# A change to a kernel

A Trainium2 kernel in raw Bass. Each change is traced through the code before it is run; then its result is given, and at the end why.

## The inputs

The reference program's inputs, by name, type and shape:

~~~text
x: float32 [6250, 256]
src: int32 [200000]
dst: int32 [200000]
L0_gnn_W: float32 [512, 256]
L0_gnn_b: float32 [256]
L0_mix_Wqkv: float32 [256, 768]
L0_mix_Wout: float32 [256, 256]
L0_mix_gamma: float32 [256]
L0_ffn_router_w: float32 [8, 256]
L0_ffn_w1: float32 [8, 256, 256]
L0_ffn_b1: float32 [8, 256]
L0_ffn_w2: float32 [8, 256, 256]
L0_ffn_b2: float32 [8, 256]
~~~

## The kernel

This version passes the check below. Parts that the changes do not touch are left out, as marked.

~~~python
from collections import namedtuple
from contextlib import ExitStack
import concourse.bass as bass
from concourse import mybir
F32 = mybir.dt.float32
F16 = mybir.dt.float16
I32 = mybir.dt.int32
U32 = mybir.dt.uint32
ALU = mybir.AluOpType
ACT = mybir.ActivationFunctionType
AX = mybir.AxisListType
P = 128
NODES = 6250
EDGES = 200000
D = 256
KC = D // P
HEADS = 8
DH = D // HEADS
EXPERTS = 8
# ... lines 20 to 24 left out
BLOCKS = -(-NODES // P)
# ... lines 26 to 28 left out
TILES = BLOCKS * P * EDGES_PER_NODE // P
EDGE_TILES = -(-EDGES // P)
TILE_NODES = P // EDGES_PER_NODE
SETS = 12
GROUP_TILES, GROUP_SPAN = 2, 11
SET_GROUPS = P // GROUP_SPAN
SET_TILES = SET_GROUPS * GROUP_TILES
SET_ROWS = SET_GROUPS * GROUP_SPAN
DENSE_TILES = SETS * SET_TILES
GROUPS_IN_ALL = SETS * SET_GROUPS
KEYS = BLOCKS * GROUP_SPAN
KEY_COLS = KEYS + KEYS % 2
HALF_HI = (range(0, BLOCKS // 2), range(BLOCKS // 2, BLOCKS))
HALF_KEYS = [slice(h.start * GROUP_SPAN, h.stop * GROUP_SPAN) for h in HALF_HI]
BUILD_BUFS = 3
DOH_RING = 8
DOH_BATCH = 4
# ... lines 46 to 51 stand in the diff
SET_NODES = SET_TILES * TILE_NODES
SET_BACK = (P - SET_NODES) // 2
FAR_ZONES = TILES // ZONE_TILES
SUM_COLS = NODES_PAD + P
CHUNK = 7
CHUNKS = BLOCKS // CHUNK
GROUP_CHUNKS = (range(0, 1), range(1, 3), range(3, 5), range(5, 7))
GROUPS = len(GROUP_CHUNKS)
GROUP_MOST = 2 * CHUNK
# ... lines 61 to 75 stand in the diff
C_COLS = 640
WEIGHT_LOADS = 10
Q_LINKS, SPLIT_LINKS = 3, 1
HEAD_LINKS = 32
ROUTE_LINKS, PICK_LINKS = 9, 7
# ... lines 81 to 87 stand in the diff
Build = namedtuple("Build", "set group")
Mult = namedtuple("Mult", "set chunk")
Finish = namedtuple("Finish", "set")
def zone_start(z):
    return TILE_NODES * (DENSE_TILES + z * ZONE_TILES) - ZONE_BACK
def set_start(s):
# ... lines 94 to 99 stand in the diff
    pieces = []
    for s in range(SETS):
        for g in range(SET_GROUPS):
            pieces.append((BUILD_COST, Build(s, g)))
            if g == 2 and s:
# ... lines 105 to 108 left out
def plan_b():
    units, pieces, given, spent, tile = [], dense_pieces(), 0.0, 0.0, 0
    for kind, tiles, budget in (("b1", B1_TILES, B1_DENSE), ("b2", B2_TILES, B2_DENSE)):
        for k in range(BLOCKS):
            given += budget
            now = []
            while pieces and spent < given:
# ... lines 116 to 120 left out
    assert not pieces
    return units, tile
UNITS, B_TILES = plan_b()
B1_UNITS, B2_UNITS = UNITS[:BLOCKS], UNITS[BLOCKS:]
HEAD0_PARTS = [range(B_TILES + sum(HEAD0_TILES[:n]), B_TILES + sum(HEAD0_TILES[:n + 1])) for n in range(3)]
# ... lines 126 to 132 stand in the diff
assert STEPS[-1][2].stop == GATHER_TILES
TILE_CALLS = [u.tiles for u in UNITS] + HEAD0_PARTS + [tiles for _, _, tiles in STEPS]
GROUP_LASTS = sorted({t[-1] for t in TILE_CALLS if len(t)} | set(range(ZONE_TILES - 1, GATHER_TILES, ZONE_TILES)))
GROUP_OF_TILE = [n for n, (a, b) in enumerate(zip([-1] + GROUP_LASTS, GROUP_LASTS)) for _ in range(b - a)]
assert len(GROUP_OF_TILE) == GATHER_TILES
def groups_through(tile):
    return GROUP_OF_TILE[tile] + 1
def dense_uses(pieces):
    return [("set", p.set) for p in pieces if isinstance(p, Finish)]
def use_order():
    order = ["base", "place", "flag"]
    for u in B1_UNITS:
        order += [("xn", u.block), *dense_uses(u.before), *dense_uses(u.after)]
        order += [("zone", z) for z in zone_ends(u.tiles)]
    order += ["k_col", "k_row"]
    for u in B2_UNITS:
        order += [*dense_uses(u.before), *dense_uses(u.after)] + [("zone", z) for z in zone_ends(u.tiles)]
    order += [("zone", z) for z in zone_ends(HEAD0_PARTS[0])] + [("q", 0), "context"]
    order += [("zone", z) for part in HEAD0_PARTS[1:] for z in zone_ends(part)] + [("tokens", 0)]
    for m, e, tiles in STEPS:
# ... lines 153 to 160 left out
        order += [("zone", z) for z in zone_ends(tiles)]
# ... lines 162 to 164 left out
USE = {name: n for n, name in enumerate(use_order())}
# ... lines 166 to 170 left out
def stand_alone(engine, passed):
    engine.sem_inc(passed, 1)
def gps_kernel(nc, x, src, dst, gnn_w, gnn_b, wqkv, wout, gamma, router_wt, w1, b1t, w2, b2, consts, out):
    with ExitStack() as ctx:
        def sb(name, cols, dt=F32, rows=P):
            return ctx.enter_context(nc.sbuf_tensor("sb_" + name, [rows, cols], dt))
        def bank(name):
            return ctx.enter_context(nc.psum_tensor("ps_" + name, [P, 512], F32))
        def sem(name):
            return ctx.enter_context(nc.semaphore(name))
# ... lines 181 to 184 left out
        turned = bank("turned")
# ... lines 186 to 195 left out
        iota_e = cst[:, C_IOTA:C_IOTA + EXPERTS]
        iota_w = cst[:, C_IOTA:C_IOTA + P]
        iota16 = sb("iota16", P, F16)
        iota_key = sb("iota_key", KEY_COLS, F16)
        shifted16 = sb("shifted16", 3 * P, F16)
        ones = sb("ones", P)
# ... lines 202 to 204 left out
        w_out = sb("w_out", KC * D)
        w_mix = sb("w_mix", KC * D)
        bias_row = sb("bias_row", D)
        gamma_row = sb("gamma_row", D)
        router = sb("router", KC * EXPERTS)
# ... lines 210 to 216 stand in the diff
        idx_now = sb("idx_now", ZONE_TILES, I32)
        rel = sb("rel", 2 * TILES, F16)
        lo_pairs = sb("lo_pairs", 2 * DENSE_TILES, F16)
        far_now = sb("far_now", ZONE_TILES)
        adj = sb("adjacency", BLOCKS * SET_ROWS + 1, F16)
        sums = sb("sums", KC * SUM_COLS)
        zone_deg = sb("zone_deg", ZONES, F16)
        set_deg = sb("set_deg", SETS, F16)
        far_deg = sb("far_deg", BLOCKS)
        zone_sb = [sb("zone_sb0", D + 1), sb("zone_sb1", D + 1)]
# ... lines 227 to 232 stand in the diff
        flag = sb("flag", 2, I32, rows=2)
        rstd = sb("rstd", BLOCKS)
        shift = sb("shift", BLOCKS)
        arena = sb("arena", BLOCKS * (2 * D + 2) // 2)
# ... lines 237 to 243 stand in the diff
        lo_pairs3 = lo_pairs[:, :].rearrange("p (t two) -> p t two", two=2)
        adj3 = adj[:, 0:BLOCKS * SET_ROWS].rearrange("p (h c) -> p h c", c=SET_ROWS)
        sums3 = sums[:, :].rearrange("p (k c) -> p k c", k=KC)
        w_kv3 = w_kv[:, :].rearrange("p (k c) -> p k c", k=KC)
        w_aq3 = w_aq[:, :].rearrange("p (k c) -> p k c", k=KC)
# ... lines 249 to 252 left out
        turned3 = turned[:, 0:D].rearrange("p (k c) -> p k c", k=KC)
        xn_all = sums[:, 0:BLOCKS * D].rearrange("p (b d) -> p b d", d=D)
        rows16 = arena[:, :].bitcast(F16).rearrange("p (b c) -> p b c", c=2 * D + 2)
        WE = EXPERTS * KC * D
        w1_sb = arena[:, 0:WE].rearrange("p (e k h) -> p e k h", e=EXPERTS, k=KC)
        w2_sb = arena[:, WE:2 * WE].rearrange("p (e k h) -> p e k h", e=EXPERTS, k=KC)
        def buf(tensor, n, first=0):
# ... lines 260 to 288 left out
        rel_wide = stage[:, 14 * D - TILES:14 * D]
        key_number = stage[:, 5 * D:5 * D + KEY_COLS]
        dist = key_onehot[:, :].bitcast(F32)[:, 0:TILES]
# ... lines 292 to 311 left out
        inv_norms = small[:, 120:122]
        h2 = small[:, 122:124]
        st6b = small[:, 124:130]
        mvb = small[:, 130:132]
        var_b = small[:, 132:133]
        inv_b = small[:, 133:134]
        h_b = small[:, 134:135]
        logits = small[:, 136:144]
        top8 = small[:, 144:152]
        pick1 = small[:, 152:160]
        rest = small[:, 160:168]
        top8b = small[:, 168:176]
        pick2 = small[:, 176:184]
        gap = small[:, 184:185]
        tanh_gap = small[:, 185:186]
        route1 = small[:, 186:187]
# ... lines 328 to 333 stand in the diff
        const_landed, dst_landed, idx_landed = sem("const_landed"), sem("dst_landed"), sem("idx_landed")
        x_landed = [sem(f"x_landed{c}") for c in range(CHUNKS)]
        weights_landed = sem("weights_landed")
        experts_landed = [sem(f"expert_landed{e}") for e in range(EXPERTS)]
# ... lines 338 to 340 left out
        place_row_made = sem("place_row_made")
# ... lines 342 to 346 left out
        edge_chain, dist_made, rel_made = sem("edge_chain"), sem("dist_made"), sem("rel_made")
        landed = [sem(f"gather_landed{r}") for r in range(RING)]
        groups_used = sem("groups_used")
        onehot_made = sem("onehot_made")
# ... lines 351 to 357 stand in the diff
        pre_idx, pre_landed = sem("pre_idx"), sem("pre_landed")
        pre_chain, pre_onehots, pre_summed = sem("pre_chain"), sem("pre_onehots"), sem("pre_summed")
        pre_copied, pre_turned, pre_added = sem("pre_copied"), sem("pre_turned"), sem("pre_added")
        xb_landed = [sem("xb_landed0"), sem("xb_landed1")]
# ... lines 362 to 390 left out
        def zone_bank(z):
            return zone_sum[0] if z < MAIN_ZONE else zone_sum[(z - MAIN_ZONE + 1) % 2]
        @block.sync
        def _(sp):
            x_rows = x.rearrange("(b p) d -> p b d", p=P)
            sp.dma_start(far.bitcast(I32), dst).then_inc(dst_landed, 16)
            for c in range(CHUNKS):
                sp.dma_start(xn_all[:, c * CHUNK:(c + 1) * CHUNK, :],
                             x_rows[:, c * CHUNK:(c + 1) * CHUNK, :]).then_inc(x_landed[c], 16)
            sp.dma_start(cst[:, :], consts).then_inc(const_landed, 16)
            sp.dma_start(idx[:, :], src).then_inc(idx_landed, 16)
# ... lines 402 to 438 left out
            def load_kv(b):
                n, rows = b % KV_BUFS, rows_of(b)
                keys = kv_dram[b * P:b * P + rows, 0:D]
                values = kv_dram[b * P:b * P + rows, D:2 * D].rearrange("p (k c) -> p k c", k=KC)
                sp.dma_start(k_b[n][0:rows], keys).then_inc(k_landed[n], 16)
                sp.dma_start(v_b[n][0:rows, :, 0:P], values).then_inc(k_landed[n], 16)
# ... lines 445 to 465 left out
            for b in range(BLOCKS):
# ... lines 467 to 471 left out
                sp.wait_ge(expert_added, (b + 1) * EXPERTS)
# ... lines 473 to 477 left out
        def _(pool):
            ends = P * SET_TILES
            pool.iota(rel_wide[:, 0:DENSE_TILES].bitcast(I32), [[SET_NODES, SETS], [0, SET_TILES]],
                      base=set_start(0), channel_multiplier=0)
            full = (TILES - DENSE_TILES) // ZONE_TILES
            done = DENSE_TILES + full * ZONE_TILES
            pool.iota(rel_wide[:, DENSE_TILES:done].bitcast(I32), [[ZONE_NODES, full], [0, ZONE_TILES]],
                      base=zone_start(0), channel_multiplier=0)
            if done < TILES:
# ... lines 487 to 494 stand in the diff
            pool.tensor_tensor(
                place_row.rearrange("p (g c) -> p g c", c=GROUP_SPAN),
                rel_wide[0:1, 0:DENSE_TILES:GROUP_TILES].unsqueeze(2).to_broadcast([1, GROUPS_IN_ALL, GROUP_SPAN]),
                row_float.unsqueeze(1).to_broadcast([1, GROUPS_IN_ALL, GROUP_SPAN]),
                ALU.add).then_inc(place_row_made, 1)
# ... lines 500 to 502 left out
            def gather(tile_idx, place, signal):
                pool.indirect_dma_start(ring3[:, place, 0:2 * D], None, table,
                                        bass.IndirectOffsetOnAxis(tile_idx, 0)).then_inc(signal, 16)
            pool.wait_ge(flag_made, 1)
            some_far = pool.value_load(flag[0:1, 0:1], min_val=0, max_val=P * NODES_PAD)
            with pool.If(some_far > 0):
                with pool.Fori(0, FAR_ZONES) as z:
                    pool.wait_ge(pre_summed, z * BLOCKS + 1)
                    pool.tensor_copy(idx_now[:, :],
                                     idx[:, bass.ds(z * ZONE_TILES, ZONE_TILES)]).then_inc(pre_idx, 1)
                    pool.wait_ge(pre_idx, z + 1)
                    stand_alone(pool, passed)
                    for j in range(ZONE_TILES):
                        gather(idx_now[:, j:j + 1], j, pre_landed)
                pool.wait_ge(pre_summed, FAR_ZONES * BLOCKS + 1)
            for j in range(GATHER_TILES):
                if j >= RING and (j == RING or groups_through(j - RING) > groups_through(j - RING - 1)):
                    pool.wait_ge(groups_used, groups_through(j - RING))
# ... lines 521 to 556 stand in the diff
                        build_group(p.set * SET_GROUPS + p.group)
                    elif isinstance(p, Mult):
                        multiply(p.set, p.chunk)
                    else:
                        place_set(p.set)
            def build_group(g):
                pe.wait_ge(dense_onehots, g * GROUP_TILES // DOH_BATCH + 1)
                for h in (0, 1):
# ... lines 565 to 567 left out
                    for n in range(GROUP_TILES):
                        place = (g * GROUP_TILES + n) % DOH_RING
                        mm = pe.matmul(build[q % BUILD_BUFS][:, 0:keys.stop - keys.start], lo_onehot3[:, place, :],
                                       key_onehot3[:, place, keys], start=n == 0, stop=n == GROUP_TILES - 1,
                                       skip_group_check=True)
                    mm.then_inc(half_built, 1)
            def multiply(s, chunk):
# ... lines 575 to 577 left out
                for h in chunk:
                    pe.matmul(set_sum[0:SET_ROWS, 0:D], adj3[:, h, :], rows16[:, h, 0:D], start=h == 0, stop=False,
                              skip_group_check=True)
                    mm = pe.matmul(set_sum[0:SET_ROWS, 0:D + 1], adj3[:, h, :], rows16[:, h, D:2 * D + 1],
                                   start=False, stop=h == BLOCKS - 1, skip_group_check=True)
                if chunk.stop == BLOCKS:
                    mm.then_inc(set_summed, 1)
            def place_set(s):
# ... lines 586 to 599 stand in the diff
            for s in range(SETS):
                mm = pe.matmul(turned[0:SET_ROWS, 2 * P + s:2 * P + s + 1],
                               place_row[:, s * SET_ROWS:(s + 1) * SET_ROWS], ones[0:1, 0:1],
                               start=True, stop=True, skip_group_check=True)
            mm.then_inc(turn_filled, 1)
            pe.wait_ge(far_reduced, 1)
            pe.wait_ge(turn_read, USE["flag"])
            pe.matmul(turned[0:1, 0:1], far_max, ones[:, 0:1], start=True, stop=True).then_inc(turn_filled, 1)
            pe.wait_ge(flag_made, 1)
            some_far = pe.value_load(flag[0:1, 0:1], min_val=0, max_val=P * NODES_PAD)
            with pe.If(some_far > 0):
                with pe.Fori(0, FAR_ZONES) as z:
                    pe.wait_ge(pre_landed, (z + 1) * (16 * ZONE_TILES))
                    stand_alone(pe, passed)
                    with pe.Fori(0, BLOCKS) as w:
                        n = z * BLOCKS + w
                        pe.wait_ge(pre_onehots, n + 1)
                        for j in range(ZONE_TILES):
                            oh, rows = onehot3[:, j, :], ring3[:, j, :]
                            pe.matmul(zone_sum[0][:, 0:D], oh, rows[:, 0:D], start=j == 0, stop=False,
                                      skip_group_check=True)
                            mm = pe.matmul(zone_sum[0][:, 0:D + 1], oh, rows[:, D:2 * D + 1], start=False,
                                           stop=j == ZONE_TILES - 1, skip_group_check=True)
                        mm.then_inc(pre_summed, 1)
# ... lines 624 to 630 left out
            def keys_values(b):
                pe.wait_ge(turn_read, USE["xn", b] + 1)
                wait(pe, kv_copied, b - 1)
                for c in range(KC):
                    mm = pe.matmul(kv_bank[b % 2][:, :], halves(xnt_b[b % 2])[:, c, :], w_kv3[:, c, :],
                                   start=c == 0, stop=c == KC - 1)
                mm.then_inc(kv_filled, 1)
            for u in B1_UNITS:
                pe.wait_ge(xn_copied, u.block + 1)
                turn(("xn", u.block), xn_b).then_inc(turn_filled, 1)
# ... lines 641 to 646 left out
            turn("k_col", k_max).then_inc(turn_filled, 1)
# ... lines 648 to 650 left out
            pe.matmul(hidden[0][:, :], zeros[:, 0:P], zeros[:, 0:1].to_broadcast([P, 512]), start=True, stop=False,
                      skip_group_check=True)
            def add_context(b):
                n, rows = b % KV_BUFS, rows_of(b)
                pe.wait_ge(k_exped, b + 1)
                for c in range(KC):
                    mm = pe.matmul(context[c], k_b[n][0:rows, c * P:(c + 1) * P], v_b[n][0:rows, c, :],
# ... lines 658 to 665 left out
            def project(b):
                pe.wait_ge(xnt_landed[b % 2], b // 2 * 16 + 16)
                wait(pe, proj_read, 2 * b)
                for c in range(KC):
                    mm = pe.matmul(proj[:, :], halves(xnt[b % 2])[:, c, :], w_aq3[:, c, :],
                                   start=c == 0, stop=c == KC - 1)
                mm.then_inc(proj_filled, 1)
            def turn_q(b):
# ... lines 674 to 682 left out
                for n, (start, degrees) in enumerate(parts):
                    move = start - b * P
                    mm = pe.matmul(turned[:, D:D + 1], shifted16[:, P - move:2 * P - move], degrees,
                                   start=n == 0, stop=n == len(parts) - 1, skip_group_check=True)
                mm.then_inc(turn_filled, 1)
            def mix(b):
# ... lines 689 to 693 left out
                for c in range(KC):
                    mm = pe.matmul(proj[:, D:2 * D], halves(q_turned[:, 0:D])[:, c, :], w_mix3[:, c, :],
# ... lines 696 to 700 left out
            def route(b):
                pe.wait_ge(turn_read, USE["logits", b])
                for c in range(KC):
                    mm = pe.matmul(turned[:, 0:EXPERTS], halves(tokens_t[b % 2])[:, c, :], router3[:, c, :],
# ... lines 705 to 710 left out
            def add_b2(b):
                pe.wait_ge(turn_read, USE["bias", b])
                pe.matmul(turned[:, 0:D], combine_t, b2_row[:, :], start=True, stop=True,
                          skip_group_check=True).then_inc(turn_filled, 1)
            def up(b, e):
# ... lines 716 to 718 left out
                for j in range(KC):
                    for c in range(KC):
                        mm = pe.matmul(hidden[e % 2][:, j * P:(j + 1) * P],
# ... lines 722 to 724 left out
            def down(n):
# ... lines 726 to 728 left out
                for c in range(KC):
                    mm = pe.matmul(expert[e % 2][:, 0:D], halves(act_h[e % len(act_h)])[:, c, :], w2_sb[:, e, c, :],
# ... lines 731 to 741 left out
            for c in range(KC):
                mm = pe.matmul(proj[:, c * D:(c + 1) * D], halves(ctx_t)[:, c, :], w_out3[:, c, :],
# ... lines 744 to 777 left out
        def _(act):
            def clear_sums(n):
                act.wait_ge(lo_made, n + 1)
                last = n == len(PIECES) - 1
                cols = sums[:, PIECES[n].start * D:KC * SUM_COLS if last else PIECES[n].stop * D]
                act.activation(cols, zeros[:, 0:1].to_broadcast([P, cols.shape[1]]),
                               ACT.Copy).then_inc(sums_cleared, 1)
            for g in range(GROUPS):
                act.wait_ge(rstd_made, g + 1)
                for n in PIECES_OF[g]:
                    for b in PIECES[n]:
                        xb = xn_all[:, b, :]
                        ins = act.activation(xb, xb, ACT.Identity, bias=shift[:, b:b + 1], scale=rstd[:, b:b + 1])
                    ins.then_inc(xn_made, 1)
                    if n < HI_ON_VECTOR:
                        act.wait_ge(xn_made, n + 1)
                        act.activation(rows16[:, PIECES[n].start:PIECES[n].stop, 0:D],
                                       xn_all[:, PIECES[n].start:PIECES[n].stop, :], ACT.Copy).then_inc(hi_made, 1)
# ... lines 796 to 799 left out
            with act.If(some_far > 0):
                with act.Fori(0, FAR_ZONES * BLOCKS) as n:
                    act.wait_ge(pre_summed, n + 2)
                    act.wait_ge(pre_added, n + 1)
                    act.activation(zone_sb[0][:, :], zone_sum[0][:, 0:D + 1], ACT.Copy).then_inc(pre_copied, 1)
                act.wait_ge(pre_added, FAR_ZONES * BLOCKS + 1)
            def copy_zones(tiles):
# ... lines 807 to 813 stand in the diff
                        for h in (0, 1):
                            q = (p.set * SET_GROUPS + p.group) * 2 + h
                            act.wait_ge(half_built, q + 1)
                            to = adj3[:, HALF_HI[h].start:HALF_HI[h].stop,
                                      p.group * GROUP_SPAN:(p.group + 1) * GROUP_SPAN]
                            keys = HALF_KEYS[h].stop - HALF_KEYS[h].start
                            act.activation(to, build[q % BUILD_BUFS][:, 0:keys].rearrange(
                                "p (h c) -> p h c", c=GROUP_SPAN), ACT.Copy).then_inc(half_evicted, 1)
                    elif isinstance(p, Mult) and p.chunk.stop == BLOCKS:
                        act.wait_ge(set_summed, p.set + 1)
                        if p.set:
                            act.wait_ge(turn_filled, USE["set", p.set - 1] + 1)
                        act.activation(set_sb[0:SET_ROWS, :], set_sum[0:SET_ROWS, 0:D + 1],
                                       ACT.Copy).then_inc(set_copied, 1)
# ... lines 828 to 832 left out
            for u in B1_UNITS:
                b = u.block
                act.wait_ge(turn_filled, USE["xn", b] + 1)
                wait(act, xnt_stored[b % 2], b // 2 * 16)
                act.activation(xnt_b[b % 2], turned[:, 0:D], ACT.Copy).then_inc(turn_read, 1)
# ... lines 838 to 843 left out
                act.activation(kv_b[b % 2], kv_bank[b % 2][:, :], ACT.Copy).then_inc(kv_copied, 1)
                copy_zones(u.tiles)
                dense(u.after)
            def exp_keys(b):
                n, rows = b % KV_BUFS, rows_of(b)
                act.wait_ge(k_shifted, b + 1)
                act.activation(k_b[n][0:rows], k_b[n][0:rows], ACT.Exp).then_inc(k_exped, 1)
# ... lines 851 to 860 left out
            def copy_q(b):
                act.wait_ge(turn_filled, USE["q", b] + 1)
# ... lines 863 to 866 left out
            def gelu(b, e):
                act.wait_ge(hidden_filled, b * EXPERTS + e + 1)
                act.wait_ge(expert_filled, b * EXPERTS + e + 1)
                for j in range(KC):
                    ins = act.activation(halves(act_h[e % len(act_h)])[:, j, :], hidden[e % 2][:, j * P:(j + 1) * P],
# ... lines 872 to 898 left out
        def _(dve):
# ... lines 900 to 919 left out
            def rsqrt_scaled(chain, v, z, h, bits, meanwhile=None):
# ... lines 921 to 923 left out
                cols = [slice(n, n + 1) for n in range(v.shape[1])]
                for three in (3.0, 3.0 * 2 ** 2, 3.0 * 16 ** 2):
                    for n in cols:
                        ins = dve.scalar_tensor_tensor(out=h[:, n], in0=z[:, n], scalar=v[:, n], in1=z[:, n],
                                                       op0=ALU.mult, op1=ALU.mult)
                    chain.link(ins, meanwhile)
                    for n in cols:
                        ins = dve.scalar_tensor_tensor(out=z[:, n], in0=h[:, n], scalar=-three, in1=z[:, n],
# ... lines 932 to 937 left out
            dve.memset(ring3[:, 0:PLACE_SLOT, 2 * D:2 * D + 1], 1.0).then_inc(cleared, 1)
            dve.memset(dist[:, FULL_TILES:TILES], 0.0).then_inc(dist_made, 1)
# ... lines 940 to 943 left out
            dve.scalar_tensor_tensor(out=rel_wide, in0=dst_i, scalar=-REACH, in1=rel_wide.bitcast(I32), op0=ALU.add,
                                     op1=ALU.subtract).then_inc(far_chain, 1)
            dve.wait_ge(far_chain, 1)
            dve.wait_ge(dist_made, 1)
            for rows, tiles in ((slice(0, P), slice(0, FULL_TILES)),
                                (slice(0, LAST_EDGES), slice(FULL_TILES, FULL_TILES + 1))):
                ins = dve.scalar_tensor_tensor(out=dist[rows, tiles], in0=rel_wide[rows, tiles], scalar=-1.0,
                                               in1=rel_wide[rows, tiles], op0=ALU.mult, op1=ALU.max)
            ins.then_inc(dist_made, 1)
            def take_stats(g):
                blocks = [b for c in GROUP_CHUNKS[g] for b in range(c * CHUNK, (c + 1) * CHUNK)]
                for n, b in enumerate(blocks):
                    if b % CHUNK == 0:
                        dve.wait_ge(x_landed[b // CHUNK], 16)
                    ins = dve.bn_stats(stats[g % 2][:, 6 * n:6 * n + 6], xn_all[:, b, :])
                    if b == blocks[-1]:
                        ins.then_inc(stats_made, 1)
                    yield
            def measure_groups():
                by_group = (P, GROUPS_IN_ALL, GROUP_TILES)
                dve.wait_ge(turn_filled, USE["base"] + 1)
                dve.scalar_tensor_tensor(
# ... lines 966 to 972 stand in the diff
            def join_distances():
                dve.wait_ge(turn_filled, USE["place"] + 1)
# ... lines 975 to 988 stand in the diff
                                  ALU.mult).then_inc(edge_chain, 1)
                yield
                dve.wait_ge(const_landed, 16)
                dve.tensor_copy(iota16[:, :], iota_w)
                yield
            def make_lo(n):
                piece = slice(PIECES[n].start, PIECES[n].stop)
                dve.wait_ge(hi_made, n + 1)
                dve.tensor_tensor(rows16[:, piece, D:2 * D], xn_all[:, piece, :], rows16[:, piece, 0:D],
                                  ALU.subtract).then_inc(lo_made, 1)
# ... lines 999 to 1002 left out
            for g in range(GROUPS):
# ... lines 1004 to 1008 left out
                for n in range(many):
                    ins = dve.bn_aggr(mean_var[:, n, :], stats[g % 2][:, 6 * n:6 * n + 6])
# ... lines 1011 to 1014 left out
                dve.scalar_tensor_tensor(out=shift[:, own], in0=mean_var[:, 0:many, 0], scalar=-1.0, in1=rstd[:, own],
                                         op0=ALU.mult, op1=ALU.mult).then_inc(rstd_made, 1)
# ... lines 1017 to 1027 left out
            dve.wait_ge(turn_filled, USE["flag"] + 1)
            dve.tensor_copy(flag[0:1, 0:1], turned[0:1, 0:1]).then_inc(turn_read, 1)
            dve.wait_ge(turn_read, USE["flag"] + 1)
# ... lines 1031 to 1034 left out
            with dve.If(some_far > 0):
                dve.wait_ge(sums_cleared, len(PIECES))
                dve.tensor_scalar(dist, dist, REACH, None, ALU.is_gt).then_inc(far_chain, 1)
                dve.wait_ge(far_chain, 2)
                dve.scalar_tensor_tensor(out=far, in0=dst_i, scalar=1.0, in1=dist, op0=ALU.add,
                                         op1=ALU.mult).then_inc(far_chain, 1)
                dve.wait_ge(far_chain, 3)
                with dve.Fori(0, FAR_ZONES) as z:
                    dve.tensor_scalar(far_now[:, :], far[:, bass.ds(z * ZONE_TILES, ZONE_TILES)], -1.0, None,
                                      ALU.add).then_inc(pre_chain, 1)
                    with dve.Fori(0, BLOCKS) as w:
# ... lines 1046 to 1048 left out
                        for j in range(ZONE_TILES):
                            ins = make_onehot(j, far_now[:, j:j + 1])
                        ins.then_inc(pre_onehots, 1)
                        dve.wait_ge(pre_onehots, n + 1)
                        dve.tensor_scalar(far_now[:, :], far_now[:, :], -float(P), None,
                                          ALU.add).then_inc(pre_chain, 1)
                        dve.wait_ge(pre_turned, n + 1)
                        window = sums3[:, :, bass.ds(w * P + ZONE_BACK, P)]
                        dve.tensor_tensor(window, turned3, window, ALU.add)
                        dve.tensor_tensor(far_deg[:, bass.ds(w, 1)], zone_sb[0][:, D:D + 1],
                                          far_deg[:, bass.ds(w, 1)], ALU.add).then_inc(pre_added, 1)
                        dve.wait_ge(pre_added, n + 2)
                    dve.wait_ge(pre_chain, z * (BLOCKS + 1) + BLOCKS + 1)
            dve.tensor_scalar(rel_pairs, rel_wide.unsqueeze(2).to_broadcast([P, TILES, 2]), REACH, None,
                              ALU.add).then_inc(rel_made, 1)
            dve.wait_ge(turn_filled, USE["place"] + 1)
            dve.memset(ring3[:, PLACE_SLOT:RING, 2 * D:2 * D + 1], 1.0).then_inc(cleared, 1)
            dve.tensor_copy(shifted16[:, :], cst[:, 0:3 * P])
            dve.wait_ge(rel_made, 1)
            def compare(to, numbers, pairs, cols):
                tiles = to.shape[1]
                return dve.tensor_tensor(
                    to.rearrange("p t (c two) -> p t c two", two=2),
# ... lines 1072 to 1093 stand in the diff
            dve.tensor_tensor(group_rel, group_out, group_rel, ALU.add).then_inc(edge_chain, 1)
            dve.wait_ge(edge_chain, 2)
            dve.tensor_copy(lo_pairs3, src_lo.bitcast(I32).unsqueeze(2).to_broadcast([P, DENSE_TILES, 2]))
            dve.scalar_tensor_tensor(out=src_hi, in0=src_hi.bitcast(I32), scalar=float(GROUP_SPAN), in1=group_rel,
                                     op0=ALU.mult, op1=ALU.add).then_inc(edge_chain, 1)
            dve.wait_ge(edge_chain, 3)
            dve.tensor_scalar(rel_pairs[:, 0:DENSE_TILES, :], src_hi.unsqueeze(2).to_broadcast([P, DENSE_TILES, 2]),
                              GROUP_REACH, None, ALU.add).then_inc(edge_chain, 1)
            dve.wait_ge(edge_chain, 4)
            def make_dense_onehots(n):
                t = n * DOH_BATCH
                if t >= DENSE_TILES:
                    return
                place = t % DOH_RING
                if t >= DOH_RING:
                    dve.wait_ge(half_built, (t + DOH_BATCH - DOH_RING) // GROUP_TILES * 2)
                compare(lo_onehot3[:, place:place + DOH_BATCH, :], iota16[:, :], lo_pairs3[:, t:t + DOH_BATCH, :], P)
                compare(key_onehot3[:, place:place + DOH_BATCH, :], iota_key[:, :],
                        rel_pairs[:, t:t + DOH_BATCH, :], KEY_COLS).then_inc(dense_onehots, 1)
# ... lines 1113 to 1115 left out
            def dense(pieces):
                for p in pieces:
# ... lines 1118 to 1121 left out
                    elif isinstance(p, Mult):
                        if p.chunk.start == 0:
                            if p.set >= 2:
                                dve.wait_ge(turn_filled, USE["set", p.set - 2] + 1)
                            dve.tensor_scalar(place_onehot[p.set % 2][0:SET_ROWS, :], iota_w[0:SET_ROWS],
                                              place_col[0:SET_ROWS, p.set:p.set + 1], None,
                                              ALU.is_equal).then_inc(placed, 1)
                    else:
                        add_set(p.set)
            def add_set(s):
                dve.wait_ge(turn_filled, USE["set", s] + 1)
                wait(dve, set_added, s)
                first = sum_col(set_start(s))
                window = sums3[:, :, first:first + P]
                dve.tensor_copy(set_deg[:, s:s + 1], turned[:, D:D + 1])
                dve.tensor_tensor(window, turned3, window, ALU.add).then_inc(set_added, 1)
                dve.wait_ge(set_added, s + 1)
                stand_alone(dve, turn_read)
            def add_zones(tiles):
                for z in zone_ends(tiles):
                    dve.wait_ge(turn_filled, USE["zone", z] + 1)
# ... lines 1143 to 1151 stand in the diff
                dve.wait_ge(k_maxed, b + 1)
                dve.tensor_tensor(k_max, k_max, kv_b[b % 2][:, 0:D], ALU.max).then_inc(k_maxed, 1)
            dve.wait_ge(sums_cleared, len(PIECES))
            for u in B1_UNITS:
                for _ in onehots(u.tiles):
# ... lines 1157 to 1164 left out
            dve.wait_ge(turn_filled, USE["k_col"] + 1)
            dve.tensor_reduce(k_col, turned3, AX.X, ALU.max).then_inc(turn_read, 1)
            dve.wait_ge(turn_read, USE["k_col"] + 1)
            for n in range(2):
                dve.wait_ge(kv_stored[n], 16 * ((BLOCKS + 1 - n) // 2))
            for n in range(KV_BUFS):
                ins = dve.memset(v_b[n][:, :, P:P + 1], 1.0)
# ... lines 1172 to 1175 left out
            dve.wait_ge(turn_filled, USE["k_row"] + 1)
            dve.tensor_copy(k_max_row, turned[:, 0:D]).then_inc(turn_read, 1)
            dve.wait_ge(turn_read, USE["k_row"] + 1)
            def shift_keys(b):
                n, rows = b % KV_BUFS, rows_of(b)
                dve.wait_ge(k_landed[n], b // KV_BUFS * 32 + 32)
                dve.tensor_tensor(k_b[n][0:rows], k_b[n][0:rows], k_max_row[0:rows],
                                  ALU.subtract).then_inc(k_shifted, 1)
# ... lines 1184 to 1302 left out
            for c in range(KC):
                ins = dve.reciprocal(ctx_scale[:, c:c + 1], context[c][:, P:P + 1])
            chain.link(ins, meanwhile)
            chain.link(dve.tensor_scalar(ctx_scale, ctx_scale, SCALE, None, ALU.mult), meanwhile)
            for c in range(KC):
                ins = dve.scalar_tensor_tensor(out=halves(ctx_sb)[:, c, :], in0=context[c][:, 0:P],
# ... lines 1309 to 1404 left out
~~~

## The check

Each version is built for the chip and then run in the instruction-level simulator with its race detector on. The run must end, and the outputs must be finite and agree with the reference within bounds. A version can fail by a data race, a semaphore race, a deadlock, NaN or inf, wrong values, a read of memory that it has not written, or a refusal by the build. The simulator fills memory that was never written with NaN and refuses most reads of bytes that still belong to an earlier tile. The race detector takes semaphore waits and drains, with what follows from them, as order. Queue order serves between TensorE's matmuls and transposes, except in the row-tile case below; on another engine it does not order a compute instruction's write after an earlier compute instruction's read, whatever the distance. It also counts as data races, when nothing orders them, two engines on one PSUM bank and 32-partition quadrant, reads included; two matmuls from different row tiles of one tiling mode into one bank and quadrant; and two Pool instructions in which different Q7 cores both read or both write the same 16 partitions, the cores being counted from each operand's start partition. A wait on an engine's compute instruction covers its earlier compute instructions. Most reads of SBUF or PSUM bytes last written under another tensor's name are refused, padding included.

## Change 1, to the kernel above

~~~diff
--- before.py
+++ after.py
@@ -46,6 +46,8 @@
 MULT_CHUNK = 7
 GATHER_TILES = EDGE_TILES - DENSE_TILES
 ZONE_TILES = 16
+QUARTER_TILES, QUARTER_ROWS = 4, 32
+QUARTERS = -(-GATHER_TILES // QUARTER_TILES)
 ZONES = -(-GATHER_TILES // ZONE_TILES)
 ZONE_NODES = ZONE_TILES * TILE_NODES
 ZONE_BACK = (P - ZONE_NODES) // 2
@@ -61,15 +63,15 @@
 PIECES = (range(0, 7), range(7, 21), range(21, 35), range(35, 42), range(42, 49))
 PIECES_OF = ((0,), (1,), (2,), (3, 4))
 RING = 24
-OH_RING = 16
-OH_BATCH = 4
-LEAD = 8
+FAR_OH_RING = 16
+ZONE_LEAD = 2
+OH_ZONES = 4
 HI_ON_VECTOR = 3
 FULL_TILES, LAST_EDGES = divmod(EDGES, P)
 REACH, GROUP_REACH = (P - 1) / 2, (GROUP_SPAN - 1) / 2
 KV_BUFS = 4
 LAG = 2
-assert BLOCKS == CHUNK * CHUNKS and DENSE_TILES % DOH_BATCH == 0 and DENSE_TILES % DOH_RING == 0
+assert BLOCKS == CHUNK * CHUNKS and DENSE_TILES % DOH_BATCH == 0
 C_EYE = P
 C_IOTA = 384
 C_MASK = 512
@@ -81,7 +83,7 @@
 B1_TILES, B2_TILES = 4, 3
 B1_DENSE, B2_DENSE = 2.1, 2.7
 BUILD_COST, HI_COST, FINISH_COST = 0.46, 0.23, 0.6
-HEAD0_TILES = (4, 4, 8)
+HEAD0_TILES = (5, 4, 8)
 MAIN_RATE = 2.6
 EARLY_EXPERTS = 6
 Unit = namedtuple("Unit", "kind block tiles before after")
@@ -94,6 +96,14 @@
     return s * SET_NODES - SET_BACK
 def sum_col(node):
     return node + ZONE_BACK
+def zone_tiles(z):
+    return min(ZONE_TILES, GATHER_TILES - z * ZONE_TILES)
+def zone_rows(z):
+    return -(-zone_tiles(z) // QUARTER_TILES) * QUARTER_ROWS
+def tile_at(j):
+    z, place = divmod(j, ZONE_TILES)
+    order = sorted(range(zone_tiles(z)), key=lambda t: (t % QUARTER_TILES, t // QUARTER_TILES))
+    return z, order[place]
 def zone_ends(tiles):
     return [j // ZONE_TILES for j in tiles if j % ZONE_TILES == ZONE_TILES - 1 or j == GATHER_TILES - 1]
 def dense_pieces():
@@ -126,7 +136,8 @@
 MAIN_TILE = HEAD0_PARTS[-1].stop
 MAIN_ZONE = -(-B_TILES // ZONE_TILES) if B_TILES % ZONE_TILES else B_TILES // ZONE_TILES
 def main_steps():
-    count = [0, 0] + [min(GATHER_TILES - MAIN_TILE, int(MAIN_RATE * k)) for k in range(BLOCKS * EXPERTS - LAG + 1)]
+    count = [0, 0] + [min(GATHER_TILES - MAIN_TILE, int(MAIN_RATE * k / QUARTER_TILES) * QUARTER_TILES)
+                      for k in range(BLOCKS * EXPERTS - LAG + 1)]
     return [(*divmod(k, EXPERTS), range(MAIN_TILE + count[k], MAIN_TILE + count[k + 1]))
             for k in range(BLOCKS * EXPERTS)]
 STEPS = main_steps()
@@ -210,7 +221,7 @@
         b1_col = sb("b1_col", EXPERTS * KC)
         b2_row = sb("b2_row", D, rows=EXPERTS)
         ring = sb("ring", RING * (2 * D + 1), F16)
-        onehot = sb("onehot", OH_RING * P, F16)
+        onehot = sb("onehot", FAR_OH_RING * P, F16)
         lo_onehot = sb("lo_onehot", DOH_RING * P, F16)
         key_onehot = sb("key_onehot", DOH_RING * KEY_COLS, F16)
         idx = sb("idx", TILES, I32)
@@ -227,6 +238,8 @@
         set_sb = sb("set_sb", D + 1)
         place_col = sb("place_col", SETS)
         place_onehot = [sb("place_onehot0", P), sb("place_onehot1", P)]
+        place_zone = sb("place_zone", ZONES)
+        zone_onehot = [sb("zone_onehot0", P), sb("zone_onehot1", P)]
         zeros = sb("zeros", P + 1)
         small = sb("small", 256)
         small_i = sb("small_i", 32, I32)
@@ -237,7 +250,8 @@
         stage = sb("stage", 14 * D)
         stats = [sb("stats0", 6 * GROUP_MOST), sb("stats1", 6 * GROUP_MOST)]
         ring3 = ring[:, :].rearrange("p (r c) -> p r c", r=RING)
-        onehot3 = onehot[:, :].rearrange("p (r c) -> p r c", r=OH_RING)
+        onehot3 = onehot[:, :].rearrange("p (r c) -> p r c", r=FAR_OH_RING)
+        quarter_onehot = onehot[:, :].rearrange("p (r c) -> p r c", r=OH_ZONES * ZONE_TILES)
         lo_onehot3 = lo_onehot[:, :].rearrange("p (r c) -> p r c", r=DOH_RING)
         key_onehot3 = key_onehot[:, :].rearrange("p (r c) -> p r c", r=DOH_RING)
         rel_pairs = rel[:, :].rearrange("p (t two) -> p t two", two=2)
@@ -328,6 +342,8 @@
         route2 = small[:, 187:188]
         combine = [small[:, 192:200], small[:, 200:208]]
         comb_part = small[:, 208:216]
+        part_col = small[:, 250:251]
+        part_number = small_i[:, 28:29]
         tile_i = small_i[:, 0:GROUP_MOST]
         top_i = small_i[:, 8:16].bitcast(U32)
         top_ib = small_i[:, 16:24].bitcast(U32)
@@ -351,7 +367,7 @@
         dense_onehots = sem("dense_onehots")
         half_built, half_evicted = sem("half_built"), sem("half_evicted")
         set_summed, set_copied, set_added = sem("set_summed"), sem("set_copied"), sem("set_added")
-        placed = sem("placed")
+        placed, zone_placed = sem("placed"), sem("zone_placed")
         zone_copied = sem("zone_copied")
         zone_added = sem("zone_added")
         turn_filled, turn_read = sem("turn_filled"), sem("turn_read")
@@ -487,8 +503,10 @@
                 pool.iota(rel_wide[:, done:TILES].bitcast(I32), [[0, TILES - done]], base=zone_start(full),
                           channel_multiplier=0)
             pool.iota(key_number.bitcast(I32), [[1, KEY_COLS]], base=0, channel_multiplier=0).then_inc(base_made, 1)
+            pool.iota(part_number, [[0, 1]], base=0, channel_multiplier=1)
             pool.iota(row_number.bitcast(I32), [[1, GROUP_SPAN]], base=0, channel_multiplier=0).then_inc(place_row_made, 1)
             pool.wait_ge(place_row_made, 1)
+            pool.tensor_copy(part_col, part_number)
             pool.tensor_copy(row_float, row_number.bitcast(I32)).then_inc(place_row_made, 1)
             pool.wait_ge(place_row_made, 2)
             pool.wait_ge(far_chain, 1)
@@ -521,36 +539,56 @@
                     stand_alone(pool, passed)
                 if j == PLACE_SLOT:
                     pool.wait_ge(cleared, 2)
-                gather(idx[:, DENSE_TILES + j:DENSE_TILES + j + 1], j % RING, landed[j % RING])
+                z, t = tile_at(j)
+                col = DENSE_TILES + z * ZONE_TILES + t
+                gather(idx[:, col:col + 1], j % RING, landed[j % RING])
         @block.tensor
         def _(pe):
             pe.sem_inc(expert_filled, len(act_h))
             pe.sem_inc(pre_summed, 1)
             def sum_tiles(tiles):
+                first = tiles.start
+                while first < tiles.stop:
+                    stop = min(first + QUARTER_TILES, tiles.stop, (first // ZONE_TILES + 1) * ZONE_TILES)
+                    sum_quarters(range(first, stop))
+                    first = stop
+            def sum_quarters(tiles):
                 for j in tiles:
-                    z, place = divmod(j, ZONE_TILES)
-                    first, last = place == 0, j in (z * ZONE_TILES + ZONE_TILES - 1, GATHER_TILES - 1)
-                    oh, rows = onehot3[:, j % OH_RING, :], ring3[:, j % RING, :]
-                    if first:
+                    z = j // ZONE_TILES
+                    if j % ZONE_TILES == 0:
                         if z == MAIN_ZONE:
                             pe.wait_ge(set_copied, SETS)
                         wait(pe, zone_copied, z if z < MAIN_ZONE else z - 1)
+                        pe.wait_ge(onehot_made, z + 1)
                     pe.wait_ge(landed[j % RING], (j // RING + 1) * 16)
-                    pe.wait_ge(onehot_made, j // OH_BATCH + 1)
-                    pe.matmul(zone_bank(z)[:, 0:D], oh, rows[:, 0:D], start=first, stop=False, skip_group_check=True)
-                    mm = pe.matmul(zone_bank(z)[:, 0:D + 1], oh, rows[:, D:2 * D + 1], start=False, stop=last,
-                                   skip_group_check=True)
-                    if j in GROUP_LASTS:
-                        mm.then_inc(groups_used, 1)
+                for part in (0, 1):
+                    for j in tiles:
+                        z, t = tile_at(j)
+                        c, n = divmod(t, QUARTER_TILES)
+                        oh = quarter_onehot[:, z % OH_ZONES * ZONE_TILES + t, :]
+                        rows, cols = ring3[:, j % RING, part * D:(part + 1) * D + part], D + part
+                        to = zone_bank(z)[c * QUARTER_ROWS:(c + 1) * QUARTER_ROWS, 0:cols]
+                        last = part == 1 and (n == QUARTER_TILES - 1 or t == zone_tiles(z) - 1)
+                        mm = pe.matmul(to, oh, rows, start=n == 0 and part == 0, stop=last, skip_group_check=True)
+                        if part == 1 and j in GROUP_LASTS:
+                            mm.then_inc(groups_used, 1)
             def turn(use, ins):
                 pe.wait_ge(turn_read, USE[use])
                 for k in range(KC):
                     t = pe.transpose(turned[:, k * P:(k + 1) * P], ins[:, k * P:(k + 1) * P], eye)
                 return t
+            def place_rows(sums_sb, to, rows):
+                for k in range(KC):
+                    pe.matmul(turned[:, k * P:(k + 1) * P], sums_sb[0:rows, k * P:(k + 1) * P], to[0:rows, :],
+                              start=True, stop=True, skip_group_check=True)
+                return pe.matmul(turned[:, D:D + 1], to[0:rows, :], sums_sb[0:rows, D:D + 1], start=True, stop=True,
+                                 skip_group_check=True)
             def turn_zones(tiles):
                 for z in zone_ends(tiles):
                     pe.wait_ge(zone_copied, z + 1)
-                    turn(("zone", z), zone_sb[z % 2]).then_inc(turn_filled, 1)
+                    pe.wait_ge(zone_placed, z + 1)
+                    pe.wait_ge(turn_read, USE["zone", z])
+                    place_rows(zone_sb[z % 2], zone_onehot[z % 2], zone_rows(z)).then_inc(turn_filled, 1)
             def dense(pieces):
                 for p in pieces:
                     if isinstance(p, Build):
@@ -586,14 +624,12 @@
                 pe.wait_ge(set_copied, s + 1)
                 pe.wait_ge(placed, s + 1)
                 pe.wait_ge(turn_read, USE["set", s])
-                to = place_onehot[s % 2][0:SET_ROWS, :]
-                for k in range(KC):
-                    pe.matmul(turned[:, k * P:(k + 1) * P], set_sb[0:SET_ROWS, k * P:(k + 1) * P], to,
-                              start=True, stop=True, skip_group_check=True)
-                pe.matmul(turned[:, D:D + 1], to, set_sb[0:SET_ROWS, D:D + 1], start=True, stop=True,
-                          skip_group_check=True).then_inc(turn_filled, 1)
+                place_rows(set_sb, place_onehot[s % 2], SET_ROWS).then_inc(turn_filled, 1)
             pe.wait_ge(far_chain, 1)
             pe.matmul(turned[:, 0:GROUPS_IN_ALL], ones[0:1, :], rel_wide[0:1, 0:DENSE_TILES:GROUP_TILES],
+                      start=True, stop=True, skip_group_check=True)
+            pe.matmul(turned[:, GROUPS_IN_ALL:GROUPS_IN_ALL + QUARTERS], ones[0:1, :],
+                      rel_wide[0:1, DENSE_TILES:EDGE_TILES:QUARTER_TILES],
                       start=True, stop=True, skip_group_check=True).then_inc(turn_filled, 1)
             pe.wait_ge(place_row_made, 3)
             pe.wait_ge(turn_read, USE["place"])
@@ -807,7 +843,9 @@
                 for z in zone_ends(tiles):
                     act.wait_ge(groups_used, groups_through(min((z + 1) * ZONE_TILES, GATHER_TILES) - 1))
                     wait(act, zone_added, z - 1)
-                    act.activation(zone_sb[z % 2][:, :], zone_bank(z)[:, 0:D + 1], ACT.Copy).then_inc(zone_copied, 1)
+                    rows = zone_rows(z)
+                    act.activation(zone_sb[z % 2][0:rows, :], zone_bank(z)[0:rows, 0:D + 1],
+                                   ACT.Copy).then_inc(zone_copied, 1)
             def dense(pieces):
                 for p in pieces:
                     if isinstance(p, Build):
@@ -966,7 +1004,22 @@
                     out=group_rel.rearrange("p (g t) -> p g t", t=GROUP_TILES),
                     in0=rel_wide[:, 0:DENSE_TILES].rearrange("p (g t) -> p g t", t=GROUP_TILES), scalar=-GROUP_REACH,
                     in1=turned[:, 0:GROUPS_IN_ALL].unsqueeze(2).to_broadcast(by_group),
-                    op0=ALU.add, op1=ALU.subtract).then_inc(turn_read, 1)
+                    op0=ALU.add, op1=ALU.subtract)
+                by_quarter = rel_wide[:, DENSE_TILES:DENSE_TILES + QUARTERS * QUARTER_TILES].rearrange(
+                    "p (q t) -> p q t", t=QUARTER_TILES)
+                quarter_base = turned[:, GROUPS_IN_ALL:GROUPS_IN_ALL + QUARTERS]
+                dve.wait_ge(dist_made, 2)
+                dve.scalar_tensor_tensor(
+                    out=by_quarter, in0=by_quarter, scalar=-REACH,
+                    in1=quarter_base.unsqueeze(2).to_broadcast([P, QUARTERS, QUARTER_TILES]),
+                    op0=ALU.add, op1=ALU.subtract).then_inc(dist_made, 1)
+                dve.wait_ge(place_row_made, 2)
+                for c in range(ZONE_TILES // QUARTER_TILES):
+                    rows = slice(c * QUARTER_ROWS, (c + 1) * QUARTER_ROWS)
+                    bases = quarter_base[rows, c::ZONE_TILES // QUARTER_TILES]
+                    ins = dve.tensor_scalar(place_zone[rows, 0:bases.shape[1]], bases, part_col[rows],
+                                            REACH - c * QUARTER_ROWS, ALU.add, ALU.add)
+                ins.then_inc(turn_read, 1)
                 dve.wait_ge(turn_read, USE["base"] + 1)
                 dve.scalar_tensor_tensor(out=group_out, in0=group_rel, scalar=-1.0, in1=group_rel, op0=ALU.mult,
                                          op1=ALU.max).then_inc(dist_made, 1)
@@ -975,14 +1028,23 @@
                 dve.tensor_scalar(place_col[0:SET_ROWS, :], turned[0:SET_ROWS, 2 * P:2 * P + SETS], REACH, None,
                                   ALU.add).then_inc(turn_read, 1)
                 yield
-                dve.wait_ge(dist_made, 3)
+                dve.wait_ge(dist_made, 4)
                 dve.scalar_tensor_tensor(out=dist[:, 0:DENSE_TILES], in0=group_out, scalar=REACH - GROUP_REACH,
                                          in1=dist[:, 0:DENSE_TILES], op0=ALU.add, op1=ALU.max).then_inc(dist_made, 1)
                 yield
-                dve.wait_ge(dist_made, 4)
+                for n, (factor, plus) in enumerate(((ALU.mult, -1.0), (ALU.add, P - QUARTER_ROWS))):
+                    dve.wait_ge(dist_made, 5 + n)
+                    for rows, tiles in ((slice(0, P), slice(DENSE_TILES, FULL_TILES)),
+                                        (slice(0, LAST_EDGES), slice(FULL_TILES, FULL_TILES + 1))):
+                        ins = dve.scalar_tensor_tensor(out=dist[rows, tiles], in0=rel_wide[rows, tiles],
+                                                       scalar=float(plus), in1=dist[rows, tiles], op0=factor,
+                                                       op1=ALU.max)
+                    ins.then_inc(dist_made, 1)
+                    yield
+                dve.wait_ge(dist_made, 7)
                 dve.tensor_reduce(far_most, dist, AX.X, ALU.max).then_inc(dist_made, 1)
                 yield
-                dve.wait_ge(dist_made, 5)
+                dve.wait_ge(dist_made, 8)
                 dve.tensor_scalar(far_max, far_most, REACH, None, ALU.is_gt).then_inc(far_reduced, 1)
                 yield
                 dve.tensor_scalar(group_out, dist[:, 0:DENSE_TILES], REACH, -20000.0, ALU.is_gt,
@@ -1072,22 +1134,29 @@
                     numbers.rearrange("p (c two) -> p c two", two=2).unsqueeze(1).to_broadcast(
                         [P, tiles, cols // 2, 2]),
                     pairs.unsqueeze(2).to_broadcast([P, tiles, cols // 2, 2]), ALU.is_equal)
-            def make_onehots(j):
-                if j >= GATHER_TILES:
+            def make_onehots(z):
+                if z >= ZONES:
                     return
-                tiles = min(OH_BATCH, GATHER_TILES - j)
-                place = j % OH_RING
-                if j + tiles > OH_RING:
-                    dve.wait_ge(groups_used, groups_through(j + tiles - OH_RING - 1))
-                compare(onehot3[:, place:place + tiles, :], iota16[:, :],
-                        rel_pairs[:, DENSE_TILES + j:DENSE_TILES + j + tiles, :], P).then_inc(onehot_made, 1)
+                first, place, tiles = z * ZONE_TILES, z % OH_ZONES * ZONE_TILES, zone_tiles(z)
+                if z >= OH_ZONES:
+                    dve.wait_ge(groups_used, groups_through((z - OH_ZONES + 1) * ZONE_TILES - 1))
+                compare(quarter_onehot[:, place:place + tiles, :], iota16[:, 0:QUARTER_ROWS],
+                        rel_pairs[:, DENSE_TILES + first:DENSE_TILES + first + tiles, :],
+                        QUARTER_ROWS).then_inc(onehot_made, 1)
             def onehots(tiles):
                 for j in tiles:
-                    if j % OH_BATCH == 0:
-                        make_onehots(j + LEAD)
+                    if j % ZONE_TILES == 0:
+                        make_onehots(j // ZONE_TILES + ZONE_LEAD)
                         yield
-            for j in range(0, LEAD, OH_BATCH):
-                make_onehots(j)
+            def place_zone_rows(z):
+                if z >= ZONES:
+                    return
+                rows = zone_rows(z)
+                dve.tensor_scalar(zone_onehot[z % 2][0:rows, :], iota_w[0:rows], place_zone[0:rows, z:z + 1], None,
+                                  ALU.is_equal).then_inc(zone_placed, 1)
+            for z in range(ZONE_LEAD):
+                make_onehots(z)
+                place_zone_rows(z)
             dve.wait_ge(idx_landed, 16)
             dve.tensor_scalar(src_hi.bitcast(I32), idx[:, 0:DENSE_TILES], 7, None, ALU.logical_shift_right)
             dve.tensor_scalar(src_lo.bitcast(I32), idx[:, 0:DENSE_TILES], P - 1, None, ALU.bitwise_and)
@@ -1143,9 +1212,11 @@
                     wait(dve, zone_added, z)
                     first = sum_col(zone_start(z))
                     window = sums3[:, :, first:first + P]
-                    dve.tensor_tensor(window, turned3, window, ALU.add).then_inc(turn_read, 1)
-                    dve.tensor_copy(zone_deg[:, z:z + 1], zone_sb[z % 2][:, D:D + 1]).then_inc(zone_added, 1)
-                    dve.wait_ge(turn_read, USE["zone", z] + 1)
+                    dve.tensor_copy(zone_deg[:, z:z + 1], turned[:, D:D + 1])
+                    dve.tensor_tensor(window, turned3, window, ALU.add).then_inc(zone_added, 1)
+                    place_zone_rows(z + 2)
+                    dve.wait_ge(zone_added, z + 1)
+                    stand_alone(dve, turn_read)
             dve.memset(k_max, -3.0e38).then_inc(k_maxed, 1)
             def max_keys(b):
                 dve.wait_ge(kv_copied, b + 1)
~~~

### Trace

1. The diff in order.
   - Constants: quarters of 4 tiles, `FAR_OH_RING`, `ZONE_LEAD`, `OH_ZONES`; one assert term dropped; `HEAD0_TILES` (5, 4, 8).
   - Helpers `zone_tiles`, `zone_rows`, `tile_at`; `main_steps` rounds to 4.
   - SBUF: `place_zone`, `zone_onehot`, a 32-column view of `onehot`, `part_col`, `part_number`; semaphore `zone_placed`.
   - Pool: one iota, one copy, gather order.
   - PE: `sum_quarters`, `place_rows`, `turn_zones`, a second base matmul into `turned`.
   - ACT: row-limited zone copy.
   - DVE: quarter bases, `dist_made` counts, one-hots per zone, `place_zone_rows`, `add_zones`.

2. Sizes. The printed arithmetic gives `EDGE_TILES` 1563, `DENSE_TILES` 12·22 = 264, `GATHER_TILES` 1299, `ZONES` 82 (zone 81 has 3 tiles) and `QUARTERS` 325. With 4 nodes per tile, `TILES` is 1568. `by_quarter` ends at column 264+1300 = 1564, inside `rel_wide`. 264 is still a multiple of 8, so the dropped assert held anyway. New SBUF is about 1.4 KB, which is small.

3. Order of tiles. `tile_at` sorts by (t % 4, t // 4), so places 0..3 are t = 0, 4, 8, 12 and go to column tiles c = 0..3 with n = 0. The gather uses `col = DENSE_TILES + z * ZONE_TILES + t` and PE uses the same `tile_at`, so ring slot and one-hot agree. Zone 81 gives t = 0, 1, 2, all c = 0, n = 0..2, with `last` at t = 2.

4. Does one quadrant's `start` wipe another's sum? The Trainium skill's PSUM page states that on trn2 `first_mm` clears bits over the bank and only the 32-partition quadrants written. Each output is exactly `c * QUARTER_ROWS:(c + 1) * QUARTER_ROWS`, so c = 2 starting in a later chunk leaves c = 0 alone. Column D is first written by part 1 of n = 0, where the bit is clear, so it overwrites. The same page allows different column tiles in one bank; all have K = 128, so no row tiles differ.

5. Chunks and `groups_used`. Can a group's last tile fall inside a chunk? B1 calls are aligned fours. In B2, taking four and three tiles per block, a call 223..225 becomes chunks [223] and [224, 225], because stop is capped at 224. Head parts are 343..347, 348..351 and 352..359; 343..347 splits into four and one. Main steps start at 360 in fours and end with three: 1299−360 = 939 is reached since 2.6·390 exceeds it, so the assert holds. Every call end and zone end is a chunk end, and its part-1 matmul is the chunk's last.

6. One-hot ring. `quarter_onehot` holds 64·32 = 2048 columns, the same as 16·128. Zone 4 waits for `groups_through(15)`, the end of zone 0, whose slot it takes; zone 81 waits for the end of zone 77. PE waits `onehot_made` z+1 at the first tile of the zone. Could DVE and PE block each other? At the start of zone z, DVE needs zone z−2 summed, at least 17 tiles back; those one-hots were already made. The old wait reached only 5 tiles back. Far-path writes to the same tensor are closed by `dve.wait_ge(pre_added, n + 2)`.

7. Base matmuls. 132 + 325 = 457 columns fit the bank. The second `start` clears bits, not data, and nothing accumulates. `turn_filled` rides on the second matmul and PE completes in order. DVE overwrites `rel_wide` only after that wait and after `dist_made` 2, so the distance read is finished. Pool's `place_row` reads only columns below 264, so no race with `by_quarter`.

8. Who fills `part_col`? The iota precedes the one that makes `place_row_made` 1; the copy precedes the one that makes it 2; DVE waits 2, and such a wait covers earlier Pool work. Both Pool operands start at partition 0. Any other users of `small` column 250 or `small_i` column 28 would lie in left-out lines; no printed one overlaps.

9. Values. `rel_wide` becomes dst − dst0 − 63.5, and adding `REACH` gives 0..31 for a hit. `place_zone` is base + p + 63.5 − 32c, the window row, in exact half-integers. Columns are 82 for c = 0 and 81 otherwise; zone 81 reads rows 0:32 only, so the unwritten cells stay unread. Each `tensor_scalar` starts its operands in one quadrant and takes one PSUM tensor.

10. `dist_made`: 1 memset, 2 absolute value, 3 by_quarter, 4 group_out, 5 dense, 6 and 7 the two bounds, 8 reduce; the waits 2, 4, 5, 6, 7, 8 match. The bounds are 63.5 − d ≤ 63.5 and d + 32.5 ≤ 63.5, that is 0 ≤ d ≤ 31, exactly what the one-hot can hit. A row beyond the zone window misses `zone_onehot` and goes to the far path, so nothing counts twice.

11. Placing. `turn_zones` waits `zone_copied`, `zone_placed` and `turn_read` before it calls `place_rows`. The product gives features by window nodes, and the degree column gives nodes by 1, as `add_zones` reads it. `place_zone_rows(z + 2)` rewrites `zone_onehot[z % 2]` after `turn_filled` for zone z, so PE has read it. ACT's reuse of `zone_sb` waits `zone_added` z−1, which follows that same `turn_filled`. `stand_alone(dve, turn_read)` comes after `dve.wait_ge(zone_added, z + 1)`, covering both reads of `turned`.

12. Head shift. Zone 21 ends at 351, formerly in part 2 and now in part 1; `use_order` walks `HEAD0_PARTS[1:]` either way. The calling lines are left out. `MAIN_ZONE` 22 starts at 352, and zone 23 waits for 22 copies before reusing `zone_sum[0]`.

13. Weighing: no fault is found. The riskiest new access is the interleaved quadrant accumulation, closed by starting only at `n == 0 and part == 0` on its own quadrant. Left-out uses of `small` and the head code remain a small risk. The forecast is a pass.

Verdict before the run: it passes the check (chance of passing: 82 in 100).

### Result

The version passed the check.

## Why change 1 passed

A near version failed with a data race:

~~~text
RaceCondition: Single-core race (core 0)
WRITE(sb_stage) without proper synchronization with prior op READ(sb_stage) which is DVE instruction #9, but this WRITE is only synchronized with DVE instructions through #8.
Prior Instruction I-21607 : DVE TensorScalarPtr wait:S[dist_made]>=1 out=[dt.float32@sb_key_onehot_set:[[2160, 128], [1, 1562]]] in=[dt.float32@sb_stage_set+2016:[[3584, 128], [1, 1562]], -1, dt.float32@sb_stage_set+2016:[[3584, 128], [1, 1562]]] op0=AluOpType.mult reverse0=False op1=AluOpType.max reverse1=False apply_transpose=False is_tensor_scalar_addr=False is_scalar_tensor_tensor=True is_tensor_tensor_scan=False negate_second_output=False 
[cut]
~~~

From that version to this one:

~~~diff
--- before.py
+++ after.py
@@ -548,6 +548,9 @@
             pe.sem_inc(pre_summed, 1)
             def sum_tiles(tiles):
-                for first in range(tiles.start, tiles.stop, QUARTER_TILES):
-                    sum_quarters(range(first, min(first + QUARTER_TILES, tiles.stop)))
+                first = tiles.start
+                while first < tiles.stop:
+                    stop = min(first + QUARTER_TILES, tiles.stop, (first // ZONE_TILES + 1) * ZONE_TILES)
+                    sum_quarters(range(first, stop))
+                    first = stop
             def sum_quarters(tiles):
                 for j in tiles:
@@ -1006,4 +1009,5 @@
                     "p (q t) -> p q t", t=QUARTER_TILES)
                 quarter_base = turned[:, GROUPS_IN_ALL:GROUPS_IN_ALL + QUARTERS]
+                dve.wait_ge(dist_made, 2)
                 dve.scalar_tensor_tensor(
                     out=by_quarter, in0=by_quarter, scalar=-REACH,
~~~

The easiest place to break is `by_quarter`, which `measure_groups` rewrites in place inside `rel_wide`. Shortly before, two DVE instructions read `rel_wide` to form `dist`, and only the second carries `ins.then_inc(dist_made, 1)`, which raises `dist_made` to 2.

`dve.wait_ge(turn_filled, USE["base"] + 1)` does not cover those reads. That count comes from PE, which waited for `far_chain` 1, raised by the earlier DVE instruction that wrote `rel_wide`. `dve.wait_ge(dist_made, 2)` covers both reads.

The near version lacks that line. Its message names the first read: `wait:S[dist_made]>=1`, `sb_stage` from column 2016 (14·256 − 1568), 1562 columns, DVE instruction #9. The write is "only synchronized with DVE instructions through #8", likely the `far_chain` producer. The write's own entry is cut, so `by_quarter` is the likely writer; it is the write that the added wait guards.

The deciding rule is the check's: on a compute engine other than TensorE, queue order does not put a write after an earlier read. The message applies it. The Trainium skill's VectorE page warns of same-engine reads after writes. No chip run is shown.

The trace in hindsight. The forecast was right. Step 7 decided it: "after `dist_made` 2, so the distance read is finished" names the wait that the near version lacks. Step 13 ranked the quadrant accumulation as riskiest, while the near run failed at the in-place write; both were closed.

Recounted: 264, 1299, 82 and 325; 132 + 325 = 457; and `dist_made` 1 to 8.

Step 2's 4 nodes per tile rests on a left-out constant; the message's 2016 offset confirms `TILES` 1568. Step 8's unprinted users of `small` and `small_i`, and step 12's calling lines, were open. The pass shows no fault the check catches there.

To carry over. When a change makes a VectorE instruction rewrite in place a buffer that earlier VectorE instructions read, check that a wait covers the last of those reads; a wait reached through another engine may cover only the buffer's producer.
